# A change to a kernel

A Trainium2 kernel in raw Bass. Each change is traced through the code before it is run; then its result is given, and at the end why.

## The inputs

The reference program's inputs, by name, type and shape:

~~~text
x: float32 [625, 512]
src: int32 [20625]
dst: int32 [20625]
edge_attr_128: float32 [20625, 128]
L0_gnn_We1: float32 [128, 512]
L0_gnn_be1: float32 [512]
L0_gnn_We2: float32 [512, 512]
L0_gnn_be2: float32 [512]
L0_gnn_Wn1: float32 [512, 512]
L0_gnn_bn1: float32 [512]
L0_gnn_Wn2: float32 [512, 512]
L0_gnn_bn2: float32 [512]
L1_gnn_W_init: float32 [512, 512]
L1_gnn_W_fwd: float32 [3, 512, 512]
L1_gnn_W_bwd: float32 [3, 512, 512]
L1_gnn_W_self: float32 [3, 512, 1536]
L2_gnn_W: float32 [512, 512]
L2_gnn_b: float32 [512]
L3_gnn_W1: float32 [512, 256]
L3_gnn_b1: float32 [256]
L3_gnn_W2: float32 [256, 128]
L3_gnn_b2: float32 [128]
L3_gnn_W3: float32 [128, 128]
L3_gnn_b3: float32 [128]
L3_gnn_W4: float32 [512, 512]
L3_gnn_b4: float32 [512]
~~~

## The kernel

This version passes the check below. Parts that the changes do not touch are left out, as marked.

~~~python
from contextlib import ExitStack
import concourse.bass as bass
from concourse import mybir
F32 = mybir.dt.float32
F32R = mybir.dt.float32r
BF16 = mybir.dt.bfloat16
F16 = mybir.dt.float16
I32 = mybir.dt.int32
ALU = mybir.AluOpType
ACT = mybir.ActivationFunctionType
AX = mybir.AxisListType.X
P = 128
N = 625
C = 5
NC = N // C
NP = N + 1
HALF = (314, 312)
F = 512
K = F // P
E = 20625
R = 128
EP = 125
ET = E // EP
PAIR = 2 * P
STEPS = (E + C * (PAIR - 1)) // PAIR
TILES = 2 * STEPS
FOLDS = 6
PERM_FOLD = 9
PERM = PERM_FOLD * FOLDS
PERM_RING = 3
LIMB_BITS = P.bit_length() - 1
# ... lines 32 to 42 stand in the diff
    UNIT[_name], ACTS[_name] = _u, _a
    _u, _a = _u + _units, _a + _acts
LAYER_UNITS, LAYER_ACTS = 31, 26
NC_BYTES = C * F * 4
EPS = 1e-5
# ... lines 48 to 54 left out
class Step:
    def __init__(self, reg, c):
        self.reg, self.c = reg, c
    def at(self, k):
        return Step(self.reg, self.c + k)
    @property
    def slot(self):
        return self.c % 2
    def count(self, per, add=0):
        if self.reg is None:
            return per * self.c + add
        return self.reg * (2 * per) + (per * self.c + add)
# ... lines 67 to 70 left out
    def wait(self, eng, sem, per, add=0):
# ... lines 72 to 82 left out
def build(nc, a, out):
    with ExitStack() as ctx:
        def sem(name):
            return ctx.enter_context(nc.semaphore(name))
        base = (nc.sbuf_base + 63) // 64 * 64
        end = nc.sbuf_usable_end
        ctx.enter_context(nc.sbuf_tensor("arena", [P, end - base - 64], mybir.dt.uint8))
        size = {F32: 4, F32R: 4, I32: 4, BF16: 2, F16: 2}
        class Region:
            def __init__(self, at):
                self.at = at
            def __call__(self, name, shape, dt):
# ... lines 95 to 97 left out
                t = nc.alloc_sbuf_tensor_at(name, shape, dt, offset=self.at)
                self.at += (n + 31) // 32 * 32
                assert self.at <= end, (name, self.at, end)
                return t
        keep = Region(base)
        x_res = keep("x_res", [NC, C, F], F32)
# ... lines 104 to 110 left out
        stats = keep("stats", [NC, C, 6], F32)
# ... lines 112 to 120 left out
        w_hi = [keep(f"w_hi{i}", [P, K, F], F32R) for i in range(3)]
        w_raw = [Region(keep.at + i * K * F * 4)(f"w_raw{i}", [P, K, F], F32) for i in range(3)]
        w_lo = [keep(f"w_lo{i}", [P, K, F], F32R) for i in range(3)]
# ... lines 124 to 189 left out
        before = pre("before", [P, P], F32)
# ... lines 191 to 216 left out
        h_hi = node("h_hi", [NC, C, F], F32R)
        h_lo = node("h_lo", [NC, C, F], F32R)
        ht_hi = node("ht_hi", [P, K, NP], F32R)
        ht_lo = node("ht_lo", [P, K, NP], F32R)
# ... lines 221 to 233 left out
        ps = ctx.enter_context(nc.psum_tensor("ps", [P, 8, 512], F32))
# ... lines 235 to 237 left out
        x_in, edges_in, small_in, h_saved = sem("x_in"), sem("edges_in"), sem("small_in"), sem("h_saved")
        consts_ready = sem("consts_ready")
        ln_stats, ln_act, ln_coef = sem("ln_stats"), sem("ln_act"), sem("ln_coef")
# ... lines 241 to 260 left out
        filled, freed, act_done = sem("filled"), sem("freed"), sem("act_done")
# ... lines 262 to 264 left out
        rdeg_ready, scaled_x, rows_part = sem("rdeg_ready"), sem("scaled_x"), sem("rows_part")
        counts_ready, ranks_read = sem("counts_ready"), sem("ranks_read")
        z_lo_ready, split_g = sem("z_lo_ready"), sem("split_g")
# ... lines 268 to 272 left out
        def _(sp):
# ... lines 274 to 279 left out
            sp.dma_start(x_res[:], a["x"].rearrange("(c p) f -> p c f", p=NC)).then_inc(x_in, 16)
# ... lines 281 to 291 left out
            def load_factors(m):
                sp.wait_ge(split_lo, m * K)
                for part, w in enumerate((a["fold_a"], a["fold_b"])):
                    sp.dma_start(stage[:, part], w[bass.ds(m, 1)].rearrange("m p (k f) -> p (m k) f", k=K)).then_inc(stage_in, 16)
# ... lines 296 to 312 left out
            for j, source in enumerate(sources):
                if j == 0:
                    sp.wait_ge(filled, UNIT["aggT"] + 1)
# ... lines 316 to 321 left out
            sp.wait_ge(freed, UNIT["h1T"])
            sp.dma_start(row_b[:], a["b4"].to_broadcast([P, F])).then_inc(bias4_in, 16)
            out3 = out.rearrange("(c p) f -> c p f", p=NC)
            for c in range(C):
                sp.wait_ge(freed, UNIT["last"] + c + 1)
                sp.dma_start(out3[c], x_res[:, c]).then_inc(out_saved, 16)
            sp.wait_ge(out_saved, 16 * C)
        @block.gpsimd
        def _(pool):
# ... lines 331 to 344 left out
            pool.affine_select(out=ident[:], in_=ident[:], compare_op=ALU.not_equal, fill=1.0,
                               base=0, pattern=[[-1, P]], channel_multiplier=1).then_inc(consts_ready, 1)
            pool.affine_select(out=before[:], in_=ones32[:], compare_op=ALU.is_gt, fill=0.0,
# ... lines 348 to 358 left out
            def pick_edges(t):
                t.wait(pool, rT_mm, 1, -1)
                pool.tensor_copy(edge_picks[t.slot][:], table[:, bass.ds(t.count(2), 2), 0]).then_inc(picked, 1)
            def pick_nodes(t):
                t.wait(pool, msg_ready, 2, -2)
                pool.tensor_copy(node_picks[t.slot][:], table[:, bass.ds(t.count(2), 2), 2]).then_inc(picked, 1)
            def gather_edges(t):
                for j in range(2):
                    pool.indirect_dma_start(
                        rbf[t.slot][:, j], None, a["edge"],
                        bass.IndirectOffsetOnAxis(ap=edge_picks[t.slot][:, j:j + 1], axis=0)).then_inc(rbf_in[t.slot], 16)
            def gather_nodes(t):
                for j in range(2):
                    pool.indirect_dma_start(
                        xg[t.slot][:, j], None, h_dram,
                        bass.IndirectOffsetOnAxis(ap=node_picks[t.slot][:, j:j + 1], axis=0)).then_inc(xg_in[t.slot], 16)
            def silu_lo(t):
                s = t.slot
                pool.wait_ge(s_hi_ready, t.count(1, 1))
                t.wait(pool, feat_mm, 2, -2)
                pool.tensor_tensor(s_lo[s][:], s32[:], s_hi[s][:], op=ALU.subtract).then_inc(s_lo_ready, 1)
# ... lines 380 to 391 left out
            def edge_step(t):
                def within(k):
                    return t.reg is not None or t.c + k < STEPS
                if within(3):
                    pick_edges(t.at(3))
                if within(1):
                    pick_nodes(t.at(1))
                    pool.wait_ge(picked, t.count(2, 6) if within(3) else t.c + STEPS + 2)
                    silu_lo(t.at(1))
                if within(1):
                    gather_nodes(t.at(1))
                if within(3):
                    gather_edges(t.at(3))
            steps(pool, STEPS, edge_step)
            pool.wait_ge(flushed, 2 * STEPS)
            for m in (adj_hi[1], adj_lo[1], ht_hi, ht_lo):
                pool.memset(m[:, :, N:NP].bitcast(F32), 0.0).then_inc(pads_ready, 1)
            pool.wait_ge(small_in, 80)
            for c in range(C):
                pool.tensor_tensor(x_res[:, c], x_res[:, c], h32[:, c], op=ALU.add).then_inc(res_ready, 1)
            for c in range(C):
                pool.wait_ge(res_ready, c + 1)
# ... lines 414 to 421 stand in the diff
                pool.wait_ge(filled, UNIT["layer2"] + 16)
                for c in range(C):
                    d = slice(c * NC, c * NC + NC)
                    pool.tensor_tensor(diag[:, 0, c], adj_hi[0][:, c, d], adj_lo[0][:, c, d],
                                       op=ALU.add).then_inc(adj_self, 1)
# ... lines 427 to 434 left out
                for c in range(C):
                    d = slice(c * NC, c * NC + NC)
                    pool.tensor_tensor(adj_lo[0][:, c, d], diag[:, 1, c], adj_hi[0][:, c, d],
                                       op=ALU.subtract).then_inc(adj_self, 1)
            for j in range(3 * (LAYERS + 1)):
                if j == 3 * LAYERS:
# ... lines 441 to 443 left out
                pool.wait_ge(filled, free[j])
                pool.tensor_copy(w_hi[j % 3][:].rearrange("p k f -> p (k f)"), wstage[:]).then_inc(w_split, 1)
                pool.wait_ge(w_split, 2 * j + 1)
                pool.tensor_tensor(w_lo[j % 3][:].rearrange("p k f -> p (k f)"), wstage[:],
                                   w_hi[j % 3][:].rearrange("p k f -> p (k f)"), op=ALU.subtract).then_inc(w_split, 1)
        @block.scalar
        def _(act):
            act.wait_ge(consts_ready, 11)
            def norm(k):
                act.wait_ge(ln_stats, 2 * C * (k + 1))
                act.activation(std[:], mv[:, :, 1], ACT.Sqrt, bias=eps_col[0:NC, :]).then_inc(ln_act, 1)
                act.wait_ge(ln_coef, 2 * (k + 1))
                for c in range(C):
                    act.activation(h32[:, c], x_res[:, c], ACT.Relu, bias=shift[:, c:c + 1],
                                   scale=rstd[:, c:c + 1]).then_inc(ln_act, 1)
            def weights_high(start, end):
                for i in range(start, end):
# ... lines 461 to 464 left out
                    act.activation(WEIGHTS[i][0][:], WEIGHTS[i][2][:], ACT.Copy).then_inc(weights_hi, 1)
            def fold(m):
                act.wait_ge(stage_in, (m + 1) * 32)
                wait_rounds(act, fold_mm, m, K)
                for k in range(K):
                    act.activation(fold_hi[:, :, k], stage[:, :, k], ACT.Copy).then_inc(split_hi, 1)
                if isinstance(m, int):
                    weights_high(0, 2)
                    norm(0)
                    act.wait_ge(limbs_ready, 1)
                for u in range(K):
                    for i in range(PERM_UNIT[u], PERM_UNIT[u + 1]):
                        act.wait_ge(hots_made, (m * PERM_FOLD + i) * 3 + 2)
                        for part in (1, 2):
                            act.activation(marked[i % PERM_RING][:, part], hot_hi[i % PERM_RING][:], ACT.Copy,
                                           scale=limb[:, part, bass.ds(m * PERM_FOLD + i, 1)]).then_inc(marks_made, 1)
# ... lines 481 to 483 left out
                    act.activation(folded[:, u], ps[:, 1 + u], ACT.Copy).then_inc(fold_ev, 1)
# ... lines 485 to 487 left out
            def rows_hi(t):
                s = t.slot
                act.wait_ge(rT_mm, t.count(1, 1))
                t.wait(act, z1_mm, 2, -2)
                act.activation(rT_hi[s][:], ps[:, 0, 0:PAIR], ACT.Copy).then_inc(rT_hi_ready, 1)
            def silu(t):
                s = t.slot
                t.wait(act, s_lo_ready, 1)
                t.wait(act, s_hi_ready, 1)
                for u in range(K):
                    act.wait_ge(z1_mm, t.count(2, u // 2 + 1))
                    act.activation(s32[:, u], ps[:, 1 + u // 2, (u % 2) * PAIR:(u % 2) * PAIR + PAIR],
# ... lines 500 to 502 left out
                act.activation(s_hi[s][:], s32[:], ACT.Copy).then_inc(s_hi_ready, 1)
            def message_hi(t, j):
                s = t.slot
                act.wait_ge(msg_ready, t.count(2, j + 1))
                t.wait(act, scat_mm, 2, -2)
                act.activation(m_hi[s][:, j], msg[j][:], ACT.Copy).then_inc(m_hi_ready, 1)
# ... lines 509 to 513 left out
            def edge_step(t):
                if t.reg is not None or t.c + 1 < STEPS:
                    silu(t.at(1))
                if t.reg is not None or t.c + 2 < STEPS:
                    rows_hi(t.at(2))
# ... lines 519 to 521 left out
            def copy_units(stage_name, n, view, func=ACT.Copy):
                for i in range(n):
                    act.wait_ge(filled, UNIT[stage_name] + i + 1)
                    dst, src = view(i)
                    act.activation(dst, src, func).then_inc(act_done, 1)
            def bank(u):
                return ps[:, u % 8]
            def turned(stage_name):
                return lambda c: (ht_hi[:, :, c * NC:c * NC + NC],
                                  bank(UNIT[stage_name] + c)[:, 0:K * NC].rearrange("p (k n) -> p k n", k=K))
            act.wait_ge(flushed, 2 * STEPS)
            copy_units("aggT", C, turned("aggT"))
            for i in range(2 * K):
                u = UNIT["mlp1"] + i
                g, half, w = i // 2, i % 2, HALF[i % 2]
                cols = slice(half * HALF[0], half * HALF[0] + w)
                act.wait_ge(filled, u + 1)
                if i >= 2:
                    act.wait_ge(freed, u - 1)
                act.activation(z32[:, i % 2, 0:w], bank(u)[:, 0:w], ACT.Silu, bias=bn1[:, g:g + 1]).then_inc(act_done, 1)
                act.wait_ge(act_done, ACTS["mlp1"] + 2 * i + 1)
                act.activation(s1_hi[:, g, cols], z32[:, i % 2, 0:w], ACT.Copy).then_inc(act_done, 1)
            act.activation(adj_hi[0][:], acc3, ACT.Copy).then_inc(act_done, 1)
            def adjT_hi(i):
                j, part = i // 2, i % 2
                cols = slice(0, 4 * NC) if part == 0 else slice(4 * NC, N)
                w = 4 * NC if part == 0 else NC
                return adj_hi[1][:, j, cols], bank(UNIT["adjT"] + i)[0:NC, 0:w]
# ... lines 550 to 565 stand in the diff
                for i in range(16):
                    d, f, half, w = i // 8, i % 8 // 2, i % 2, HALF[i % 2]
                    cols = slice(half * HALF[0], half * HALF[0] + w)
                    act.wait_ge(freed, count(i + 1))
# ... lines 570 to 579 stand in the diff
            act.wait_ge(deg_step, 5)
            act.activation(root_col[:], deg_col[:], ACT.Sqrt).then_inc(deg_root, 1)
            norm(2)
            copy_units("h2T", C, turned("h2T"))
            for c in range(C):
                act.wait_ge(freed, UNIT["lin2"] + c + 1)
                act.activation(h_hi[:, c], g32[:, c], ACT.Copy, scale=dinv_col[:, 0, c:c + 1]).then_inc(act_done, 1)
            for half in range(2):
                act.wait_ge(freed, UNIT["sumrow"] + half + 1)
                cols = slice(half * HALF[0], half * HALF[0] + HALF[half])
                act.activation(root_row[:, cols], deg_row[:, cols], ACT.Sqrt).then_inc(act_done, 1)
            norm(3)
            copy_units("h3T", C, turned("h3T"))
            def conv(name, lin, f0, chunks):
                for c in range(C):
                    act.wait_ge(filled, UNIT[lin] + c + 1)
                    w = chunks * P
                    act.activation(h_hi[:, c, 0:w], bank(UNIT[lin] + c)[0:NC, 0:w], ACT.Copy,
                                   scale=dinv_col[:, 1, c:c + 1]).then_inc(act_done, 1)
                for i in range(2 * chunks):
# ... lines 600 to 605 left out
                    act.activation(relu32[:, i % 2, 0:w], z32[:, i % 2, 0:w], ACT.Relu,
                                   bias=conv_bias[:, f:f + 1]).then_inc(act_done, 1)
                    act.wait_ge(act_done, ACTS[name] + 2 * i + 1)
                    act.activation(ht_hi[:, f, cols], relu32[:, i % 2, 0:w], ACT.Copy).then_inc(act_done, 1)
            conv("conv_a", "lin_a", 0, 2)
            conv("conv_b", "lin_b", 2, 1)
            conv("conv_c", "lin_c", 3, 1)
        @block.tensor
        def _(pe):
            def three(outp, left, right, start, stop):
                (lh, ll), (rh, rl) = left, right
                pe.matmul(outp, lh, rh, start=start, stop=False)
                pe.matmul(outp, lh, rl, start=False, stop=False)
                return pe.matmul(outp, ll, rh, start=False, stop=stop)
            pe.wait_ge(consts_ready, 12)
            pe.wait_ge(counts_ready, 1)
            pe.matmul(ps[0:EP, 0, 0:C], before[0:EP, 0:EP], counts32[:], start=True, stop=True).then_inc(rank_mm, 1)
            pe.matmul(ps[0:EP, 1, 0:C], ones32[0:EP, 0:EP], counts32[:], start=True, stop=True).then_inc(rank_mm, 1)
            pe.wait_ge(ranks_read, 1)
            def fold(m):
                for u in range(K):
                    wait_rounds(pe, fold_ev, m, K, u + 1 - K)
                    for k in range(K):
# ... lines 629 to 632 left out
                        mm = three(ps[:, 1 + u], (fold_hi[:, 0, k, f], fold_lo[:, 0, k, f]),
                                   (fold_hi[:, 1, k], fold_lo[:, 1, k]), k == 0, k == K - 1)
                    mm.then_inc(fold_mm, 1)
                    for i in range(PERM_UNIT[u], PERM_UNIT[u + 1]):
                        pe.wait_ge(hots_made, (m * PERM_FOLD + i) * 3 + 3)
                        pe.wait_ge(marks_made, (m * PERM_FOLD + i) * 2 + 2)
                        pe.matmul(ps[:, 5, 0:3 * TILES], hot_lo[i % PERM_RING][:],
# ... lines 640 to 647 left out
            def turn_rows(t):
                s = t.slot
                pe.wait_ge(rbf_in[s], t.rounds(32))
                t.wait(pe, rT_lo_ready, 1)
                pe.transpose(ps[:, 0, 0:P], rbf[s][:, 0], ident[:])
                pe.transpose(ps[:, 0, P:PAIR], rbf[s][:, 1], ident[:]).then_inc(rT_mm, 1)
            def first_layer(t):
                s = t.slot
# ... lines 656 to 658 left out
                for u in range(K):
                    f = slice(u * P, u * P + P)
                    mm = three(ps[:, 1 + u // 2, (u % 2) * PAIR:(u % 2) * PAIR + PAIR],
                               (we1_hi[:, f], we1_lo[:, f]), (rT_hi[s][:], rT_lo[s][:]), True, True)
                    if u % 2:
                        mm.then_inc(z1_mm, 1)
            def second_layer(t, j):
                s = t.slot
# ... lines 667 to 670 left out
                for k in range(K):
                    mm = three(ps[:, 3 + j], (s_hi[s][:, k, e], s_lo[s][:, k, e]),
                               (we2_hi[:, k], we2_lo[:, k]), k == 0, k == K - 1)
                mm.then_inc(feat_mm, 1)
            def scatter(t):
                s = t.slot
# ... lines 677 to 680 left out
                for j in range(2):
                    pe.matmul(ps[0:NC, 5], oh_src[s][:, j, 0:NC], m_hi[s][:, j], start=j == 0, stop=False)
                    mm = pe.matmul(ps[0:NC, 5], oh_src[s][:, j, 0:NC], m_lo[s][:, j], start=False, stop=j == 1)
                mm.then_inc(scat_mm, 1)
                t.wait(pe, flushed, 2)
                for j in range(2):
                    pe.matmul(ps[0:NC, 6], oh_srcb[s][:, j, 0:NC], oh_dst[s][:, j, 0:512], start=j == 0, stop=j == 1)
                for j in range(2):
                    mm = pe.matmul(ps[0:NC, 7, 0:NP - 512], oh_srcb[s][:, j, 0:NC], oh_dst[s][:, j, 512:NP],
                                   start=j == 0, stop=j == 1)
                mm.then_inc(scat_mm, 1)
# ... lines 692 to 696 left out
            def edge_step(t):
                if t.reg is not None or t.c + 1 < STEPS:
                    first_layer(t.at(1))
                second_layer(t, 0)
                if t.reg is not None or t.c + 2 < STEPS:
                    turn_rows(t.at(2))
                second_layer(t, 1)
                if t.reg is not None or t.c > 0:
                    scatter(t.at(-1))
            steps(pe, STEPS, edge_step)
            scatter(Step(None, STEPS - 1))
            def unit(u):
                if u >= 8:
                    pe.wait_ge(freed, u - 7)
                return ps[:, u % 8]
            def turn(stage_name, src, ready, *need):
                for c in range(C):
                    pe.wait_ge(ready, need[0] + c if len(need) == 1 else need[0])
                    b = unit(UNIT[stage_name] + c)
                    for k in range(K):
                        mm = pe.transpose(b[:, k * NC:k * NC + NC], src(c, k), ident[0:NC, 0:NC])
                    mm.then_inc(filled, 1)
            def halves(i):
                w = HALF[i % 2]
                return slice((i % 2) * HALF[0], (i % 2) * HALF[0] + w), w
# ... lines 722 to 737 stand in the diff
            turn("aggT", lambda c, k: agg3[:, c, k * P:k * P + P], flushed, 2 * STEPS, 0)
            pe.wait_ge(pads_ready, 4)
            pe.wait_ge(act_done, ACTS["aggT"] + C)
            pe.wait_ge(freed, UNIT["aggT"] + C)
            for i in range(2 * K):
                g = slice(i // 2 * P, i // 2 * P + P)
                cols, w = halves(i)
                b = unit(UNIT["mlp1"] + i)
                for k in range(K):
# ... lines 747 to 755 stand in the diff
                    mm = three(b[0:NC], (s1_hi[:, k, n], s1_lo[:, k, n]), (w_hi[1][:, k], w_lo[1][:, k]),
                               k == 0, k == K - 1)
                mm.then_inc(filled, 1)
            for j in range(C):
                n = slice(j * NC, j * NC + NC)
                for part in range(2):
                    b = unit(UNIT["adjT"] + 2 * j + part)
                    for c in (range(4) if part == 0 else [4]):
                        at = c * NC if part == 0 else 0
# ... lines 765 to 784 stand in the diff
                    cols, w = halves(i)
                    b = unit(UNIT["degrow"] + 2 * d + i)
                    for c in range(C):
                        pe.matmul(b[:, 0:w], ones[0:NC, :], adj_hi[d][:, c, cols], start=c == 0, stop=False)
                        mm = pe.matmul(b[:, 0:w], ones[0:NC, :], adj_lo[d][:, c, cols], start=False, stop=c == C - 1)
                    mm.then_inc(filled, 1)
            def layer(l, last):
                def count(n):
                    return l * LAYER_UNITS + (UNIT["layer0"] + n)
# ... lines 794 to 800 stand in the diff
                    b = layer_unit(i)
                    fs = slice(f * P, f * P + P)
                    for c in range(C):
                        mm = three(b[:, 0:w], (h_hi[:, c, fs], h_lo[:, c, fs]),
# ... lines 805 to 812 stand in the diff
                            pe.wait_ge(z_lo_ready, l * 16 + 8 * m)
                        for k in range(K):
# ... lines 815 to 840 stand in the diff
            for i in range(2):
                cols, w = halves(i)
                b = unit(UNIT["sumrow"] + i)
                for c in range(C):
                    pe.matmul(b[:, 0:w], ones[0:NC, :], adj_hi[0][:, c, cols], start=c == 0, stop=False)
# ... lines 846 to 883 stand in the diff
                dve.wait_ge(ln_act, (1 + C) * k + 1)
                dve.reciprocal(rstd[:], std[:]).then_inc(ln_coef, 1)
                dve.wait_ge(ln_coef, 2 * k + 1)
                dve.scalar_tensor_tensor(out=shift[:], in0=mv[:, :, 0], scalar=-1.0, in1=rstd[:],
                                         op0=ALU.mult, op1=ALU.mult).then_inc(ln_coef, 1)
# ... lines 889 to 901 left out
            link(dve.tensor_tensor(member[:], reach[:, 0:C], reach[:, 1:C + 1], op=ALU.subtract))
# ... lines 903 to 907 left out
            link(dve.tensor_scalar(total_i[:], ps[0:EP, 1, 0:C], float(PAIR - 1), None, ALU.add))
# ... lines 909 to 912 left out
            link(dve.tensor_tensor(first[:], upto[:], chunks_f[:], op=ALU.subtract))
            link(dve.scalar_tensor_tensor(out=offset[:], in0=first[:], scalar=float(PAIR), in1=ps[0:EP, 0, 0:C],
# ... lines 915 to 946 left out
            def weights_low(start, end):
                for i in range(start, end):
                    high, low, raw = WEIGHTS[i]
                    dve.wait_ge(weights_hi, i + 1)
                    dve.tensor_tensor(low[:], raw[:], high[:], op=ALU.subtract).then_inc(weights_lo, 1)
            def fold(m):
                wait_rounds(dve, fold_mm, m, K)
                for k in range(K):
                    dve.wait_ge(split_hi, m * K + k + 1)
                    dve.tensor_tensor(fold_lo[:, :, k], stage[:, :, k], fold_hi[:, :, k],
                                      op=ALU.subtract).then_inc(split_lo, 1)
# ... lines 958 to 964 stand in the diff
                        dve.wait_ge(perm_mm, m * PERM_FOLD + (i - PERM_RING + 1))
                    dve.tensor_scalar(hot_lo[i % PERM_RING][:], iota_d[0:EP, 0:P], slot_lo[:, col], None,
                                      ALU.is_equal).then_inc(hots_made, 1)
                    dve.tensor_scalar(hot_hi[i % PERM_RING][:], iota_d[0:EP, 0:TILES], slot_hi[:, col], None,
# ... lines 969 to 978 left out
            perm3 = ps[:, 5, 0:3 * TILES].rearrange("p (b t) -> p b t", b=3)
# ... lines 980 to 988 left out
            for field, part in enumerate((perm_e[:], perm_i[:, 2], perm3[:, 2])):
                dve.tensor_tensor(table[:, :, field], table[:, :, field], part, op=ALU.add).then_inc(table_ready, 1)
# ... lines 991 to 997 left out
            def rows_lo(t):
                s = t.slot
                dve.wait_ge(rT_hi_ready, t.count(1, 1))
                dve.tensor_tensor(rT_lo[s][:], ps[:, 0, 0:PAIR], rT_hi[s][:], op=ALU.subtract).then_inc(rT_lo_ready, 1)
            def edge_feature(t, j):
                dve.wait_ge(feat_mm, t.count(2, j + 1))
                t.wait(dve, msg_ready, 2, j - 1)
                dve.tensor_tensor(feat[j][:], ps[:, 3 + j], row_a[:], op=ALU.add).then_inc(feat_ready, 1)
            def message(t, j):
                s = t.slot
# ... lines 1008 to 1011 left out
            def message_lo(t, j):
                s = t.slot
                dve.wait_ge(m_hi_ready, t.count(2, j + 1))
                dve.tensor_tensor(m_lo[s][:, j], msg[j][:], m_hi[s][:, j], op=ALU.subtract).then_inc(m_lo_ready, 1)
            def one_hots(t):
                s = t.slot
# ... lines 1018 to 1026 left out
            def flush(t):
# ... lines 1028 to 1032 left out
                dve.tensor_tensor(agg, ps[0:NC, 5], agg, op=ALU.add).then_inc(flushed, 1)
                dve.wait_ge(scat_mm, t.count(2, 2))
                t.wait(dve, flushed, 2)
                dve.tensor_tensor(adj, ps[0:NC, 6:8].rearrange("p b n -> p (b n)")[:, 0:NP], adj,
# ... lines 1037 to 1040 left out
            def edge_step(t):
# ... lines 1042 to 1044 left out
                if t.reg is not None or t.c + 2 < STEPS:
                    rows_lo(t.at(2))
# ... lines 1047 to 1049 left out
                if t.reg is not None or t.c > 0:
                    flush(t.at(-1))
# ... lines 1052 to 1057 left out
            def turned_lo(name):
                for c in range(C):
                    n = slice(c * NC, c * NC + NC)
                    dve.wait_ge(act_done, ACTS[name] + c + 1)
                    dve.tensor_tensor(ht_lo[:, :, n],
                                      bank(UNIT[name] + c)[:, 0:K * NC].rearrange("p (k n) -> p k n", k=K),
                                      ht_hi[:, :, n], op=ALU.subtract).then_inc(freed, 1)
            turned_lo("aggT")
            for i in range(2 * K):
                cols, w = halves(i)
                dve.wait_ge(act_done, ACTS["mlp1"] + 2 * i + 2)
                dve.tensor_tensor(s1_lo[:, i // 2, cols], z32[:, i % 2, 0:w], s1_hi[:, i // 2, cols],
                                  op=ALU.subtract).then_inc(freed, 1)
            for c in range(C):
# ... lines 1072 to 1078 stand in the diff
                dve.wait_ge(act_done, ACTS["adjT"] + 1 + i + 1)
# ... lines 1080 to 1099 stand in the diff
                    dve.wait_ge(filled, UNIT["degrow"] + 2 * d + i + 1)
                    dve.tensor_scalar(z32[:, i, 0:w], bank(UNIT["degrow"] + 2 * d + i)[:, 0:w], 1.0, None,
                                      ALU.max).then_inc(freed, 1)
                for i in range(2):
                    cols, w = halves(i)
                    dve.wait_ge(freed, UNIT["degrow"] + 2 * d + i + 1)
# ... lines 1106 to 1115 left out
            def layer(l, last):
                def count(n):
                    return l * LAYER_UNITS + (UNIT["layer0"] + n)
                def acts(n):
                    return l * LAYER_ACTS + (ACTS["layer0"] + n)
                def scale(i):
                    d = i // 8
                    cols, w = halves(i)
                    dve.wait_ge(filled, count(i + 1))
# ... lines 1125 to 1128 left out
                    dve.tensor_tensor(z32[:, i % 2, 0:w], ps[:, i % 8, 0:w], rdeg[d][:, cols], op=ALU.mult).then_inc(freed, 1)
                def low(i):
                    cols, w = halves(i)
                    d, f = i // 8, i % 8 // 2
                    dve.wait_ge(act_done, acts(i + 1))
                    dve.tensor_tensor(z_lo[d][:, f, cols], z32[:, i % 2, 0:w], z_hi[d][:, f, cols],
                                      op=ALU.subtract).then_inc(z_lo_ready, 1)
                scale(0)
                for i in range(1, 16):
                    scale(i)
                    low(i - 1)
                low(15)
                if last:
                    for c in range(C):
# ... lines 1143 to 1157 stand in the diff
                dve.wait_ge(filled, UNIT["lin2"] + c + 1)
                dve.tensor_tensor(g32[:, c], bank(UNIT["lin2"] + c)[0:NC], row_a[0:NC], op=ALU.add).then_inc(freed, 1)
            for c in range(C):
                dve.wait_ge(freed, UNIT["lin2"] + c + 1)
                dve.wait_ge(act_done, ACTS["lin2"] + c + 1)
                dve.scalar_tensor_tensor(out=h_lo[:, c], in0=g32[:, c], scalar=dinv_col[:, 0, c:c + 1],
                                         in1=h_hi[:, c], op0=ALU.mult, op1=ALU.subtract).then_inc(split_g, 1)
            for c in range(C):
                dve.wait_ge(filled, UNIT["conv2"] + c + 1)
# ... lines 1167 to 1180 stand in the diff
            dve.wait_ge(bias4_in, 16)
            dve.wait_ge(ln_act, 4 * (1 + C))
            for c in range(C):
                dve.tensor_tensor(x_res[:, c], x_res[:, c], row_b[0:NC], op=ALU.add).then_inc(scaled_x, 1)
            turned_lo("h3T")
            def conv(lin, name, f0, chunks):
                for c in range(C):
                    w = chunks * P
                    dve.wait_ge(act_done, ACTS[lin] + c + 1)
                    dve.scalar_tensor_tensor(out=h_lo[:, c, 0:w], in0=bank(UNIT[lin] + c)[0:NC, 0:w],
                                             scalar=dinv_col[:, 1, c:c + 1], in1=h_hi[:, c, 0:w],
                                             op0=ALU.mult, op1=ALU.subtract).then_inc(freed, 1)
                for i in range(2 * chunks):
                    cols, w = halves(i)
                    f = f0 + i // 2
                    dve.wait_ge(filled, UNIT[name] + i + 1)
                    if i >= 2:
                        dve.wait_ge(act_done, ACTS[name] + 2 * i - 3)
                    dve.tensor_tensor(z32[:, i % 2, 0:w], bank(UNIT[name] + i)[:, 0:w], dinv_row[:, cols],
                                      op=ALU.mult).then_inc(scaled, 1)
                    dve.wait_ge(act_done, ACTS[name] + 2 * i + 2)
                    dve.tensor_tensor(ht_lo[:, f, cols], relu32[:, i % 2, 0:w], ht_hi[:, f, cols],
                                      op=ALU.subtract).then_inc(freed, 1)
            conv("lin_a", "conv_a", 0, 2)
            conv("lin_b", "conv_b", 2, 1)
            conv("lin_c", "conv_c", 3, 1)
            dve.wait_ge(scaled_x, 2 * C)
            for c in range(C):
                dve.wait_ge(filled, UNIT["last"] + c + 1)
                dve.tensor_tensor(x_res[:, c], bank(UNIT["last"] + c)[0:NC], x_res[:, c], op=ALU.add).then_inc(freed, 1)
def kernel(**inputs):
# ... lines 1212 to 1219 left out
    for l in range(LAYERS):
        t = w_self[l].T
        selfw.append(packed(t[0:F]))
# ... lines 1223 to 1227 left out
    data = {
# ... lines 1229 to 1235 left out
        "lin2": packed(g["L2_gnn_W"].T), "b2": g["L2_gnn_b"].reshape(1, F),
# ... lines 1237 to 1249 left out
~~~

## The check

Each version is built for the chip and then run in the instruction-level simulator with its race detector on. The run must end, and the outputs must be finite and agree with the reference within bounds. A version can fail by a data race, a semaphore race, a deadlock, NaN or inf, wrong values, a read of memory that it has not written, or a refusal by the build. The simulator fills memory that was never written with NaN and refuses most reads of bytes that still belong to an earlier tile.

## Change 1, to the kernel above

~~~diff
--- before.py
+++ after.py
@@ -32,11 +32,23 @@
 LIMB_SHIFT, LIMB_MASK = 4, 15
 LAYERS = 3
 W1C, W2C, W3C = 256, 128, 128
-UNITS = [("aggT", 5, 5), ("mlp1", 8, 16), ("mlp2", 5, 0), ("adjT", 10, 11), ("h1T", 5, 5), ("init", 5, 5),
-         ("initT", 10, 5), ("degrow", 4, 0), ("layer0", 31, 26), ("layer1", 31, 26), ("layer2", 21, 16),
+UNITS = [("aggT", 5, 5), ("mlp1", 8, 16), ("mlp2", 5, 0), ("adjT", 10, 11), ("h1T", 5, 5), ("init", 15, 10),
+         ("degrow", 4, 0), ("layer0", 31, 26), ("layer1", 31, 26), ("layer2", 21, 16),
          ("h2T", 5, 5), ("lin2", 5, 5), ("conv2", 5, 0), ("sumrow", 2, 2), ("h3T", 5, 5), ("lin_a", 5, 5),
          ("conv_a", 4, 8), ("lin_b", 5, 5), ("conv_b", 2, 4), ("lin_c", 5, 5), ("conv_c", 2, 4), ("last", 5, 0)]
 PERM_UNIT = [PERM_FOLD * u // K for u in range(K + 1)]
+WOVEN, OUT_AT, TURN_AT = [], [0] * C, [0] * C
+_at = 0
+for _c in range(C + 1):
+    if _c < C:
+        WOVEN.append(("out", _c, _at))
+        OUT_AT[_c] = _at
+        _at += 1
+    if _c > 0:
+        WOVEN.append(("turn", _c - 1, _at))
+        TURN_AT[_c - 1] = _at
+        _at += 2
+OUT_END, WOVEN_UNITS = OUT_AT[C - 1] + 1, _at
 UNIT, ACTS = {}, {}
 _u = _a = 0
 for _name, _units, _acts in UNITS:
@@ -414,8 +426,8 @@
                 pool.tensor_tensor(x_res[:, c], x_res[:, c], row_b[0:NC], op=ALU.add).then_inc(res_ready, 1)
             pool.wait_ge(act_done, ACTS["adjT"] + 1)
             pool.tensor_tensor(adj_lo[0][:], acc3, adj_hi[0][:], op=ALU.subtract).then_inc(adj_split, 1)
-            layer_end = [UNIT[f"layer{l}"] + 16 + C for l in range(LAYERS)]
-            free = [UNIT["mlp1"] + 8, UNIT["mlp2"] + C, UNIT["init"] + C]
+            layer_end = [UNIT[f"layer{l}"] + 16 + (OUT_END if l < LAYERS - 1 else C) for l in range(LAYERS)]
+            free = [UNIT["mlp1"] + 8, UNIT["mlp2"] + C, UNIT["init"] + OUT_END]
             for l in range(LAYERS):
                 free += [layer_end[l]] * 3
             def add_loops():
@@ -550,16 +562,17 @@
             norm(1)
             copy_units("adjT", 2 * C, adjT_hi)
             copy_units("h1T", C, turned("h1T"))
-            def node_rows(unit):
-                return lambda c: (h_hi[:, c], bank(unit + c)[0:NC, :])
-            copy_units("init", C, node_rows(UNIT["init"]), ACT.Relu)
-            def turned_hi(unit, count):
-                for c in range(C):
-                    act.wait_ge(filled, count(2 * c + 1))
-                    act.activation(ht_hi[:, :, c * NC:c * NC + NC],
-                                   ps[:, (unit + 2 * c) % 8, 0:K * NC].rearrange("p (k n) -> p k n", k=K),
-                                   ACT.Copy).then_inc(act_done, 1)
-            turned_hi(UNIT["initT"], lambda n: UNIT["initT"] + n)
+            def out_and_turned(count, bank_of):
+                for what, c, at in WOVEN:
+                    act.wait_ge(filled, count(at + 1))
+                    b = bank_of(at)
+                    if what == "out":
+                        act.activation(h_hi[:, c], b[0:NC], ACT.Relu).then_inc(act_done, 1)
+                    else:
+                        act.activation(ht_hi[:, :, c * NC:c * NC + NC],
+                                       b[:, 0:K * NC].rearrange("p (k n) -> p k n", k=K),
+                                       ACT.Copy).then_inc(act_done, 1)
+            out_and_turned(lambda n: UNIT["init"] + n, lambda n: bank(UNIT["init"] + n))
             def layer(l, last):
                 def count(n):
                     return l * LAYER_UNITS + (UNIT["layer0"] + n)
@@ -570,10 +583,7 @@
                     act.activation(z_hi[d][:, f, cols], z32[:, i % 2, 0:w], ACT.Copy).then_inc(act_done, 1)
                 if last:
                     return
-                for c in range(C):
-                    act.wait_ge(filled, count(17 + c))
-                    act.activation(h_hi[:, c], ps[0:NC, (16 + c) % 8], ACT.Relu).then_inc(act_done, 1)
-                turned_hi(21, lambda n: count(21 + n))
+                out_and_turned(lambda n: count(16 + n), lambda n: ps[:, (16 + n) % 8])
             with act.Fori(0, LAYERS - 1) as l:
                 layer(l, False)
             layer(LAYERS - 1, True)
@@ -722,16 +732,20 @@
             def ht(k, c):
                 n = slice(c * NC, c * NC + NC)
                 return ht_hi[:, k, n], ht_lo[:, k, n]
-            def linear(stage_name, slot, width, at=0, ks=range(K)):
+            def linear(stage_name, slot, width, need, at=0, ks=range(K)):
                 ks = list(ks)
                 hi = w_hi[slot][:].rearrange("p k f -> p (k f)")
                 lo = w_lo[slot][:].rearrange("p k f -> p (k f)")
                 for c in range(C):
+                    pe.wait_ge(act_done, need(c)[0])
+                    pe.wait_ge(freed, need(c)[1])
                     b = unit(UNIT[stage_name] + c)
                     for n, k in enumerate(ks):
                         w = slice(at + n * width, at + n * width + width)
                         mm = three(b[0:NC, 0:width], ht(k, c), (hi[:, w], lo[:, w]), n == 0, n == len(ks) - 1)
                     mm.then_inc(filled, 1)
+            def after_turn(stage_name):
+                return lambda c: (ACTS[stage_name] + c + 1, UNIT[stage_name] + c + 1)
             pe.wait_ge(flushed, 2 * STEPS)
             pe.wait_ge(weights_hi, len(WEIGHTS))
             pe.wait_ge(weights_lo, len(WEIGHTS))
@@ -747,9 +761,10 @@
                     mm = three(b[:, 0:w], (w_hi[0][:, k, g], w_lo[0][:, k, g]),
                                (ht_hi[:, k, cols], ht_lo[:, k, cols]), k == 0, k == K - 1)
                 mm.then_inc(filled, 1)
-            pe.wait_ge(act_done, ACTS["mlp1"] + 4 * K)
-            pe.wait_ge(freed, UNIT["mlp1"] + 2 * K)
             for c in range(C):
+                last = 2 * K - 1 if c < 2 else 2 * K
+                pe.wait_ge(act_done, ACTS["mlp1"] + 2 * last)
+                pe.wait_ge(freed, UNIT["mlp1"] + last)
                 n = slice(c * NC, c * NC + NC)
                 b = unit(UNIT["mlp2"] + c)
                 for k in range(K):
@@ -765,20 +780,25 @@
                         mm = pe.transpose(b[0:NC, at:at + NC], acc3[:, c, n], ident[0:NC, 0:NC])
                     mm.then_inc(filled, 1)
             turn("h1T", lambda c, k: h32[:, c, k * P:k * P + P], ln_act, 2 * (1 + C) - C + 1)
-            pe.wait_ge(act_done, ACTS["h1T"] + C)
-            pe.wait_ge(freed, UNIT["h1T"] + C)
-            linear("init", 2, F)
-            def turn_split(count, unit_of):
-                for c in range(C):
+            def out_and_turn(count, unit_of, out_chunk):
+                for what, c, at in WOVEN:
+                    if what == "out":
+                        out_chunk(c, unit_of(at)).then_inc(filled, 1)
+                        continue
+                    pe.wait_ge(freed, count(OUT_AT[c] + 1))
                     for part, src in enumerate((h_hi, h_lo)):
-                        b = unit_of(2 * c + part)
+                        b = unit_of(at + part)
                         for k in range(K):
                             mm = pe.transpose(b[:, k * NC:k * NC + NC],
                                               src[:, c, k * P:k * P + P].bitcast(F32), ident[0:NC, 0:NC])
                         mm.then_inc(filled, 1)
-            pe.wait_ge(act_done, ACTS["init"] + C)
-            pe.wait_ge(freed, UNIT["init"] + C)
-            turn_split(None, lambda n: unit(UNIT["initT"] + n))
+            def init_chunk(c, b):
+                pe.wait_ge(act_done, ACTS["h1T"] + c + 1)
+                pe.wait_ge(freed, UNIT["h1T"] + c + 1)
+                for k in range(K):
+                    mm = three(b[0:NC], ht(k, c), (w_hi[2][:, k], w_lo[2][:, k]), k == 0, k == K - 1)
+                return mm
+            out_and_turn(lambda n: UNIT["init"] + n, lambda n: unit(UNIT["init"] + n), init_chunk)
             pe.wait_ge(adj_split, 1)
             for d in range(2):
                 for i in range(2):
@@ -794,7 +814,7 @@
                 def layer_unit(n):
                     pe.wait_ge(freed, count(n - 6 if n < 8 else n - 7))
                     return ps[:, n % 8]
-                pe.wait_ge(freed, count(0))
+                pe.wait_ge(freed, count(OUT_END - WOVEN_UNITS))
                 for i in range(16):
                     d, f = i // 8, i % 8 // 2
                     cols, w = halves(i)
@@ -805,8 +825,7 @@
                                    (adj_hi[d][:, c, cols], adj_lo[d][:, c, cols]), c == 0, c == C - 1)
                     mm.then_inc(filled, 1)
                 pe.wait_ge(w_split, (l + 1) * 6)
-                for c in range(C):
-                    b = layer_unit(16 + c)
+                def out_chunk(c, b):
                     n = slice(c * NC, c * NC + NC)
                     for m in range(3):
                         if c == 0 and m:
@@ -815,26 +834,27 @@
                             left = ht(k, c) if m == 0 else (z_hi[m - 1][:, k, n], z_lo[m - 1][:, k, n])
                             mm = three(b[0:NC], left, (w_hi[m][:, k], w_lo[m][:, k]),
                                        m == 0 and k == 0, m == 2 and k == K - 1)
-                    mm.then_inc(filled, 1)
-                if not last:
-                    pe.wait_ge(freed, count(16 + C))
-                    turn_split(None, lambda n: layer_unit(21 + n))
+                    return mm
+                if last:
+                    for c in range(C):
+                        out_chunk(c, layer_unit(16 + c)).then_inc(filled, 1)
+                else:
+                    out_and_turn(lambda n: count(16 + n), lambda n: layer_unit(16 + n), out_chunk)
             with pe.Fori(0, LAYERS - 1) as l:
                 layer(l, False)
             layer(LAYERS - 1, True)
             pe.wait_ge(freed, UNIT["h2T"])
             turn("h2T", lambda c, k: h32[:, c, k * P:k * P + P], ln_act, 3 * (1 + C) - C + 1)
-            pe.wait_ge(act_done, ACTS["h2T"] + C)
-            pe.wait_ge(freed, UNIT["h2T"] + C)
             pe.wait_ge(w_split, 2 * 3 * LAYERS + 2)
-            linear("lin2", 0, F)
-            pe.wait_ge(act_done, ACTS["lin2"] + C)
-            pe.wait_ge(split_g, C)
+            linear("lin2", 0, F, after_turn("h2T"))
             pe.wait_ge(adj_self, 3 * C + 1)
             for c in range(C):
                 n = slice(c * NC, c * NC + NC)
                 b = unit(UNIT["conv2"] + c)
                 for q in range(C):
+                    if c == 0:
+                        pe.wait_ge(act_done, ACTS["lin2"] + q + 1)
+                        pe.wait_ge(split_g, q + 1)
                     mm = three(b[0:NC], (adj_hi[0][:, q, n], adj_lo[0][:, q, n]), (h_hi[:, q], h_lo[:, q]),
                                q == 0, q == C - 1)
                 mm.then_inc(filled, 1)
@@ -846,38 +866,36 @@
                     mm = pe.matmul(b[:, 0:w], ones[0:NC, :], adj_lo[0][:, c, cols], start=False, stop=c == C - 1)
                 mm.then_inc(filled, 1)
             turn("h3T", lambda c, k: h32[:, c, k * P:k * P + P], ln_act, 4 * (1 + C) - C + 1)
-            pe.wait_ge(act_done, ACTS["h3T"] + C)
-            pe.wait_ge(freed, UNIT["h3T"] + C)
             pe.wait_ge(w_split, 2 * 3 * LAYERS + 4)
             def conv(lin, name, f0, chunks):
-                pe.wait_ge(act_done, ACTS[lin] + C)
-                pe.wait_ge(freed, UNIT[lin] + C)
                 for i in range(2 * chunks):
                     fs = slice(i // 2 * P, i // 2 * P + P)
                     cols, w = halves(i)
                     b = unit(UNIT[name] + i)
                     for c in range(C):
+                        if i == 0:
+                            pe.wait_ge(act_done, ACTS[lin] + c + 1)
+                            pe.wait_ge(freed, UNIT[lin] + c + 1)
                         mm = three(b[:, 0:w], (h_hi[:, c, fs], h_lo[:, c, fs]),
                                    (adj_hi[0][:, c, cols], adj_lo[0][:, c, cols]), c == 0, c == C - 1)
                     mm.then_inc(filled, 1)
-                pe.wait_ge(act_done, ACTS[name] + 4 * chunks)
-                pe.wait_ge(freed, UNIT[name] + 2 * chunks)
-            linear("lin_a", 1, W1C)
+            def after_conv(name, chunks):
+                return lambda c: (ACTS[name] + 2 * (2 * chunks - (c < 2)), UNIT[name] + 2 * chunks - (c < 2))
+            linear("lin_a", 1, W1C, after_turn("h3T"))
             conv("lin_a", "conv_a", 0, 2)
-            linear("lin_b", 1, W2C, at=K * W1C, ks=(0, 1))
+            linear("lin_b", 1, W2C, after_conv("conv_a", 2), at=K * W1C, ks=(0, 1))
             conv("lin_b", "conv_b", 2, 1)
-            linear("lin_c", 1, W3C, at=K * W1C + 2 * W2C, ks=(2,))
+            linear("lin_c", 1, W3C, after_conv("conv_b", 1), at=K * W1C + 2 * W2C, ks=(2,))
             conv("lin_c", "conv_c", 3, 1)
             pe.wait_ge(w_split, 2 * 3 * (LAYERS + 1))
-            linear("last", 2, F)
+            linear("last", 2, F, after_conv("conv_c", 1))
         @block.vector
         def _(dve):
             def bank(u):
                 return ps[:, u % 8]
-            def norm(k, ready, need):
-                for c in range(C):
-                    dve.wait_ge(ready, need)
-                    dve.bn_stats(stats[:, c], x_res[:, c]).then_inc(ln_stats, 1)
+            def row_stats(c):
+                dve.bn_stats(stats[:, c], x_res[:, c]).then_inc(ln_stats, 1)
+            def norm(k):
                 dve.wait_ge(ln_stats, 2 * C * k + C)
                 for c in range(C):
                     dve.bn_aggr(mv[:, c], stats[:, c]).then_inc(ln_stats, 1)
@@ -958,7 +976,10 @@
                 if isinstance(m, int):
                     limbs()
                     weights_low(0, 2)
-                    norm(0, x_in, 16)
+                    dve.wait_ge(x_in, 16)
+                    for c in range(C):
+                        row_stats(c)
+                    norm(0)
                 for i in range(PERM_FOLD):
                     col = bass.ds(m * PERM_FOLD + i, 1)
                     if not isinstance(m, int) or m > 0 or i >= PERM_RING:
@@ -1072,7 +1093,9 @@
                 dve.wait_ge(filled, UNIT["mlp2"] + c + 1)
                 dve.wait_ge(res_ready, 2 * C)
                 dve.tensor_tensor(x_res[:, c], bank(UNIT["mlp2"] + c)[0:NC], x_res[:, c], op=ALU.add).then_inc(freed, 1)
-            norm(1, freed, UNIT["mlp2"] + C)
+                dve.wait_ge(freed, UNIT["mlp2"] + c + 1)
+                row_stats(c)
+            norm(1)
             for i in range(2 * C):
                 cols = slice(0, 4 * NC) if i % 2 == 0 else slice(4 * NC, N)
                 w = 4 * NC if i % 2 == 0 else NC
@@ -1080,20 +1103,18 @@
                 dve.tensor_tensor(adj_lo[1][:, i // 2, cols], bank(UNIT["adjT"] + i)[0:NC, 0:w],
                                   adj_hi[1][:, i // 2, cols], op=ALU.subtract).then_inc(freed, 1)
             turned_lo("h1T")
-            def rows_relu_lo(count, bank_of, acts):
-                for c in range(C):
-                    dve.wait_ge(act_done, acts(c + 1))
-                    dve.scalar_tensor_tensor(out=h_lo[:, c], in0=bank_of(c)[0:NC], scalar=0.0, in1=h_hi[:, c],
-                                             op0=ALU.max, op1=ALU.subtract).then_inc(freed, 1)
-            def turned_pairs(bank_of, fill, acts):
-                for c in range(C):
-                    dve.wait_ge(filled, fill(2 * c + 2))
-                    dve.wait_ge(act_done, acts(c + 1))
-                    dve.tensor_copy(ht_lo[:, :, c * NC:c * NC + NC],
-                                    bank_of(2 * c + 1)[:, 0:K * NC].rearrange("p (k n) -> p k n", k=K)).then_inc(freed, 2)
-            rows_relu_lo(None, lambda c: bank(UNIT["init"] + c), lambda n: ACTS["init"] + n)
-            turned_pairs(lambda n: bank(UNIT["initT"] + n), lambda n: UNIT["initT"] + n,
-                         lambda n: ACTS["initT"] + n)
+            def out_and_turned(count, bank_of, acts):
+                for i, (what, c, at) in enumerate(WOVEN):
+                    if what == "out":
+                        dve.wait_ge(act_done, acts(i + 1))
+                        dve.scalar_tensor_tensor(out=h_lo[:, c], in0=bank_of(at)[0:NC], scalar=0.0, in1=h_hi[:, c],
+                                                 op0=ALU.max, op1=ALU.subtract).then_inc(freed, 1)
+                    else:
+                        dve.wait_ge(filled, count(at + 2))
+                        dve.wait_ge(act_done, acts(i + 1))
+                        dve.tensor_copy(ht_lo[:, :, c * NC:c * NC + NC],
+                                        bank_of(at + 1)[:, 0:K * NC].rearrange("p (k n) -> p k n", k=K)).then_inc(freed, 2)
+            out_and_turned(lambda n: UNIT["init"] + n, lambda n: bank(UNIT["init"] + n), lambda n: ACTS["init"] + n)
             for d in range(2):
                 for i in range(2):
                     cols, w = halves(i)
@@ -1143,15 +1164,16 @@
                         dve.wait_ge(filled, count(17 + c))
                         dve.scalar_tensor_tensor(out=x_res[:, c], in0=ps[0:NC, (16 + c) % 8], scalar=0.0,
                                                  in1=x_res[:, c], op0=ALU.max, op1=ALU.add).then_inc(freed, 1)
+                        dve.wait_ge(freed, count(17 + c))
+                        row_stats(c)
                     return
-                rows_relu_lo(None, lambda c: ps[:, (16 + c) % 8], lambda n: acts(16 + n))
-                turned_pairs(lambda n: ps[:, (21 + n) % 8], lambda n: count(21 + n), lambda n: acts(21 + n))
+                out_and_turned(lambda n: count(16 + n), lambda n: ps[:, (16 + n) % 8], lambda n: acts(16 + n))
             with dve.Fori(0, LAYERS - 1) as l:
                 layer(l, False)
             layer(LAYERS - 1, True)
+            norm(2)
             dve.wait_ge(deg_root, 1)
             dve.reciprocal(dinv_col[:], root_col[:]).then_inc(deg_step, 1)
-            norm(2, freed, UNIT["h2T"])
             turned_lo("h2T")
             dve.wait_ge(bias2_in, 16)
             for c in range(C):
@@ -1167,14 +1189,15 @@
                 dve.wait_ge(split_g, C)
                 dve.tensor_scalar(g32[:, c], bank(UNIT["conv2"] + c)[0:NC], dinv_col[:, 0, c:c + 1], 0.0,
                                   ALU.mult, ALU.max).then_inc(freed, 1)
-            for c in range(C):
                 dve.wait_ge(freed, UNIT["conv2"] + c + 1)
                 dve.tensor_tensor(x_res[:, c], x_res[:, c], g32[:, c], op=ALU.add).then_inc(scaled_x, 1)
+                dve.wait_ge(scaled_x, c + 1)
+                row_stats(c)
             for i in range(2):
                 cols, w = halves(i)
                 dve.wait_ge(filled, UNIT["sumrow"] + i + 1)
                 dve.tensor_scalar(deg_row[:, cols], bank(UNIT["sumrow"] + i)[:, 0:w], 1.0, None, ALU.max).then_inc(freed, 1)
-            norm(3, scaled_x, C)
+            norm(3)
             dve.wait_ge(act_done, ACTS["sumrow"] + 2)
             dve.reciprocal(dinv_row[:], root_row[:]).then_inc(rdeg_ready, 1)
             dve.wait_ge(rdeg_ready, 5)
~~~

### Trace

1. Hunks in order.
 - Constants: `init` and `initT` merge into `("init", 15, 10)`. New tables are `WOVEN`, `OUT_AT`, `TURN_AT`, `OUT_END`, `WOVEN_UNITS`.
 - Pool: `layer_end` and `free` use `OUT_END`, for semaphore `filled` and the `w_hi`/`w_lo` slots.
 - Scalar: `out_and_turned` replaces `node_rows` and `turned_hi`, for init and for the layers (`h_hi`, `ht_hi`, `act_done`).
 - Tensor: `linear` gains `need`; mlp2 waits per chunk; `out_and_turn` weaves outputs and transposes; the layer's opening wait changes from `count(0)` to `count(OUT_END - WOVEN_UNITS)`; conv2 and `conv` wait per chunk.
 - Vector: `row_stats` is split out of `norm`; `out_and_turned` replaces two functions; `norm(2)` moves before the `dinv_col` reciprocal.

2. Tables by hand. The loop gives out0 at 0, out1 at 1, turn0 at 2, out2 at 4, turn1 at 5, out3 at 7, turn2 at 8, out4 at 10, turn3 at 11, turn4 at 13. So `OUT_AT` is [0,1,4,7,10], `OUT_END` is 11 and `WOVEN_UNITS` is 15. `WOVEN` has 10 entries, matching 10 acts in init and 16 + 10 = 26 in a layer. Units per layer are 16 + 15 = 31, matching `LAYER_UNITS`.

3. Unit bases: aggT 0, mlp1 5, mlp2 13, adjT 18, h1T 28, init 33, degrow 48, layer0 52, layer1 83, layer2 114, h2T 135. The totals are unchanged from the old table (5 + 10 = 15).

4. Does init's weave keep the counters aligned? Tensor adds 1 to `filled` per output and 1 per transpose part; Vector adds 1 to `freed` per output and 2 per turn, in the same order. First trip: unit 33 is out0 and unit 34 is out1, then turn0 waits `freed >= 33 + 0 + 1`, which `h_lo[:, 0]` raises after Vector has waited for Scalar's `act_done`. Middle: turn2 at units 41 and 42 waits for freed 41, which is out3's bank 0 not yet needed but out2's and turn1's done. `OUT_AT[2] + 1` is 5, so that particular wait is 38; `unit(41)` itself waits for 34 and `unit(42)` for 35. Correction: 38 is the binding value, and it covers out2's `h_lo`. Last: turn4 waits for 44, and out4 frees unit 43. No cycle appears, since each wait names an earlier unit.

5. Is `ht` overwritten too soon? turn c writes `ht_hi` columns of chunk c after `filled` for its transposes, which follow out c's reads on the same Tensor queue; the Trainium skill states that matmuls start and complete in program order. That closes it.

6. Pool's free list: `UNIT["init"] + OUT_END` is 44, which is exactly out4's increment, the last reader of `w_hi[2]` in init. For layers it is `16 + 11` units, again out4. Good.

7. The layer's opening wait. `count(OUT_END - WOVEN_UNITS)` is `count(-4)`. For layer1 it is 83 - 4 = 79, which is layer0's rel 27 = 16 + 11, so all `h_lo` chunks are written. For layer0 it is 52 - 4 = 48. What are units 48 to 51? They are not the last turns but the four degrow units. Freed 48 covers all of init, hence `h_hi` and `h_lo`, but no degrow unit.

8. Does `layer_unit` protect the degrow banks instead? degrow uses `ps[:, u % 8]`, units 48, 49, 50, 51 in banks 0, 1, 2, 3. The layer uses `ps[:, n % 8]`, so layer0 units 0 to 3 take banks 0 to 3 too. Its wait is `count(n - 6 if n < 8 ...)`: n=0 gives 46, n=1 gives 47, n=2 gives 48, n=3 gives 49. Safety needs 49, 50, 51, 52. With the opening wait at 48, every one falls short by at least one unit.

9. Is some other edge present? Between degrow's `mm.then_inc(filled, 1)` and the layer's first matmul the printed lines hold only definitions and these waits; `pe.wait_ge(w_split, (l + 1) * 6)` comes after the 16 units. degrow's own `unit(51)` waits only for freed 44. Vector reads bank 0 in `dve.tensor_scalar(z32[:, i, 0:w], bank(UNIT["degrow"] + 2 * d + i)...)` after `filled >= 49`, and announces it as freed 49. Tensor's `three(b[:, 0:w], ...)` for layer0 n=0 into bank 0 therefore has no order with that read. For d=1 the reads of banks 2 and 3 come after d=0's further Vector work, while n=2 needs only 48.

10. Did the old line close this? `pe.wait_ge(freed, count(0))` demanded 52, so all four degrow reads were finished. That wait is the one lost. The Trainium skill also says that a Tensor write with a Vector read in one bank and quadrant at once is a collision.

11. Do layers 1 and 2 share this? In layer1, bank n (n up to 6) was last used at rel n - 7, and `count(n - 6)` covers it; bank 7 was used at rel -8 and `count(1)` covers it. Those layers are sound. `ht` for the last turns is covered by `count(9)` at n=16.

12. Remaining places. mlp2 with c below 2 reads columns up to 249, below `HALF[0]` = 314, so 7 units suffice. `after_conv("conv_b", 1)` gives acts +2 and freed +1 for the first two chunks, again half 0. `row_stats(c)` in mlp2, layer2 and conv2 each follows a wait on the same chunk's write. `norm(2)` before the reciprocal depends on Scalar's `deg_step >= 5`; the lines that raise the first five are left out, but no printed Vector increment was moved behind `norm(2)` except the reciprocal that needs `deg_root`, which Scalar posts before its own `norm(2)`. conv2's waits at c=0 cover all q before c=1.

13. Weighing. Nothing found before layer0 breaks an order. The first fault expected is at layer0: Tensor writes PSUM banks 0 to 3 with only init's units known to be freed, while Vector may still read degrow there. The missing order holds on every schedule, so a detector working from semaphore order should report it; overwritten degree sums would be the later consequence. A data race on PSUM is forecast.

Verdict before the run: it fails with a data race (chance of passing: 4 in 100).

### Result

The version failed with a data race.

~~~text
PsumBankConflict: PSUM bank conflict (core 0): PE WRITE(ps) and the earlier DVE READ(ps) both use PSUM bank 0, partitions 0-31, and nothing orders them: the earlier instruction is DVE instruction #1589 and engine PE is only synchronized with DVE instructions through #1588.
Prior Instruction I-5619 : DVE TensorScalarPtr wait:S[filled]>=49 out=[dt.float32@z32_182_set:[[628, 128], [1, 314]]] in=[dt.float32@ps_set:[[4096, 128], [1, 314]], 1] op0=AluOpType.max reverse0=False op1=AluOpType.bypass reverse1=False apply_transpose=False is_tensor_scalar_addr=False is_scalar_tensor_tensor=False is_tensor_tensor_scan=False negate_second_output=False  update:S[freed]++1
Current Instruction I-3095 :  PE Matmult wait:S[freed]>=R[PE_tmp_3092] out=[dt.float32@ps_set:[[4096, 128], [1, 314]]] in=[dt.float32r@adj_hi_172_set:[[3130, 125], [1, 314]], dt.float32r@h_hi_178_set:[[2560, 125], [1, 128]]] start_tensor_calc=True stop_tensor_calc=False tile_size=(128, 128) tile_position=(0, 0) 
~~~

## Trying a fix

Steps 7 to 10 found it: DVE #1589 waits `filled` 49 and reads `degrow` in bank 0; PE is ordered only through #1588, `freed` 48. A repair needs `freed` 49 to 52 for layer0's first four units; `layer_unit` supplies this while keeping the early opening wait.

~~~diff
--- before.py
+++ after.py
@@ -813,5 +813,5 @@
                     return l * LAYER_UNITS + (UNIT["layer0"] + n)
                 def layer_unit(n):
-                    pe.wait_ge(freed, count(n - 6 if n < 8 else n - 7))
+                    pe.wait_ge(freed, count(n - 3 if n < 4 else n - 6 if n < 8 else n - 7))
                     return ps[:, n % 8]
                 pe.wait_ge(freed, count(OUT_END - WOVEN_UNITS))
~~~

For layer0, n of 0 to 3 now waits for `freed` 49 to 52, one `degrow` read each; banks 4 to 7 were freed by 48. In later layers the same counts are at least the former ones and name only earlier units, so no cycle arises. The remaining risk is a second fault in the woven stages, hidden until now; the printed counts there agree. Chance of passing: 88 in 100.

The patched version passed the check.

The pass confirms that the added order clears the reported conflict and that none hidden behind it was reported in this check; the patched version was not run on a chip. The patch cures the fault but orders more than needed. In layer1 and layer2, `count(n - 3)` also makes units 0 and 1 wait for turn3's copy and units 2 and 3 for turn4's. Since unit 0 already waits for `count(-3)`, the opening wait for `count(-4)` no longer binds, and part of the overlap that it allowed is given up. A wait confined to layer0 would keep it.

## Why change 1 failed

The reuse was protected by the removed `pe.wait_ge(freed, count(0))`, which demanded 52 at layer0. What decides the case is the bank rule of the Trainium skill's PSUM page: a Tensor write and a Vector read in one bank and quadrant at once raise `PSUM_COLLISION`, and the read mostly gets wrong data. Even without such a collision, a read that came after the write would find layer0's sums in place of the `degrow` sums, since both use the same columns of the bank. The result on a chip could thus be wrong too (not run).

The trace in hindsight. Steps 7 to 9 decided it, with step 10 naming the lost `count(0)`. One false value stands in step 4, "waits for freed 41": the wait is 33 + 4 + 1 = 38, as that step itself then states; 38 is also reached before turn1's units 38 and 39 are freed, so "turn1's done" is not required by it. Step 6 gives 16 + 11 units for the layers; that holds for layer0 and layer1, while `layer_end` of layer2 uses 16 + `C`. Step 12 leaned on left-out lines for the earlier `deg_step` increments. The message confirms bank 0 only; banks 1 to 3 follow from the same arithmetic and were not reported. The patched version keeps the woven order, which settles the doubts about it for this check.

To carry over. When a wait at the head of a loop is loosened to suit the trip from one iteration to the next, recount it for the first trip, where other units (here `degrow`) may lie between the last writer and the loop and use the same PSUM banks.
